# Cross-attention layer followed by a routed and shared mixture of experts

A Trainium2 kernel in raw Bass, and a series of changes to it. Each change is traced through the code, then its result is given.

The kernel walks 64 blocks of 128 tokens as 32 units of two blocks, in software-pipelined steps that run attention, choose four of 32 experts per token and scatter token rows into per-expert pages in `lists`. In this first phase each row of `pay` holds 256 normalised values, a routing weight and a destination index. A second phase loads 128-row tiles back into the same `pay` bytes, runs the expert named in `tab` and scatters weighted results into `expert_out`; a third adds the shared expert and stores. TensorE, VectorE, ScalarE, GpSimd and the SyncE queue each have their own instruction stream, ordered by counting semaphores. On VectorE, `link` chains dependent instructions by raising a semaphore on each one and waiting for it.

## The inputs

The reference program's inputs, by name, type and shape:

~~~text
x: float32 [64, 128, 256]
ctx_768: float32 [64, 128, 192]
mask_BxS2_bk0: bool [64, 128]
L0_xattn_ln_x_g: float32 [192]
L0_xattn_ln_x_b: float32 [192]
L0_xattn_ln_l_g: float32 [256]
L0_xattn_ln_l_b: float32 [256]
L0_xattn_qn_g: float32 [64]
L0_xattn_kn_g: float32 [64]
L0_xattn_Wq: float32 [256, 256]
L0_xattn_Wkv: float32 [512, 192]
L0_xattn_Wlkv: float32 [512, 256]
L0_xattn_Wo: float32 [256, 256]
L0_xattn_bo: float32 [256]
L0_ffn_router_weight: float32 [32, 256]
L0_ffn_router_bias: float32 [32]
L0_ffn_gate_w: float32 [32, 128, 256]
L0_ffn_up_w: float32 [32, 128, 256]
L0_ffn_down_w: float32 [32, 256, 128]
L0_ffn_shared_gate_w: float32 [256, 256]
L0_ffn_shared_up_w: float32 [256, 256]
L0_ffn_shared_down_w: float32 [256, 256]
~~~

## The kernel

This version passes the check below. Parts that the changes do not touch are left out, as marked.

~~~python
import concourse.bass as bass
from concourse import mybir
from contextlib import ExitStack
P = 128
NB, D, DC = 64, 256, 192
H, DH = 4, 64
E, I, TOPK, NG = 32, 128, 4, 4
UNITS = NB // 2
T = NB * P
ROW = D + 2
TILES = (T * TOPK + E * (P - 1)) // P
SLOTS = 8
TILES = -(-TILES // SLOTS) * SLOTS
FILL = 4
NPT = -(-TILES // P)
KC = DC - P
LN_EPS, RMS_EPS = 1e-5, 1e-8
SCALE, ROUTE_SCALE = DH ** -0.5, 2.5
NEG = 1e30
BIG = 3e38
NOWHERE = T * TOPK + 7
class Unit:
    def __init__(self, i, par):
        self.i, self.par = i, par
        self.n = 2 * i + par
    def __add__(self, d):
        q, r = divmod(self.par + d, 2)
        return Unit(self.i + q, r)
    def exists(self):
        return not isinstance(self.n, int) or 0 <= self.n < UNITS
def ge(eng, sem, value):
    if isinstance(value, int) and value <= 0:
        return
    eng.wait_ge(sem, value)
def upto(value, cap):
    return min(value, cap) if isinstance(value, int) else value
def at(start, n):
    return slice(start, start + n) if isinstance(start, int) else bass.ds(start, n)
def steps_of_phase_a(eng, step, peeled=4):
    for s in range(4):
        step(Unit(s // 2, s % 2))
    with eng.Fori(2, (UNITS + 2 - peeled) // 2) as i:
        step(Unit(i, 0))
        step(Unit(i, 1))
    for s in range(UNITS + 2 - peeled, UNITS + 2):
        step(Unit(s // 2, s % 2))
def steps_of_phase_c(eng, step):
    for s in range(2):
        step(Unit(0, s))
    with eng.Fori(1, UNITS // 2 - 1) as i:
        step(Unit(i, 0))
        step(Unit(i, 1))
    for s in range(UNITS - 2, UNITS + 1):
        step(Unit(s // 2, s % 2))
RSQRT_STEPS = 8
N_LINKS = 4 + RSQRT_STEPS
G_LINKS, C_LINKS, R_LINKS = 8, 16, 26
H_LINKS = 12
K_LINKS = 1 + RSQRT_STEPS
BLANK_UNIT = 16 * 2 * TOPK // FILL
CONSTS = 23
MADE = 16
def build(nc, x, ctx, mask, ln_x_g, ln_x_b, ln_l_g, ln_l_b, qn_g, kn_g, wq, wkv, wlkv, wo, bo,
          rw, rb, gate, up, down, sgate, sup, sdown, out):
    fp32, bf16, i32, u8 = mybir.dt.float32, mybir.dt.bfloat16, mybir.dt.int32, mybir.dt.uint8
    ALU, ACT, AX = mybir.AluOpType, mybir.ActivationFunctionType, mybir.AxisListType.X
    lists = nc.dram_tensor("lists", [TILES * P, ROW], fp32).ap()
    expert_out = nc.dram_tensor("expert_out", [T * TOPK, D], fp32).ap()
    tile_table = nc.dram_tensor("tile_table", [NPT * P], i32).ap()
    with ExitStack() as c:
        def sb(name, shape, dt=fp32):
            return c.enter_context(nc.sbuf_tensor(name, shape, dt))
        def pb(name, shape):
            return c.enter_context(nc.psum_tensor(name, shape, fp32))
        def sem(name):
            return c.enter_context(nc.semaphore(name))
        x1 = sb("x1", [P, NB, D])
        mr = sb("mr", [P, NB, 2])
        ident = sb("ident", [P, P])
        w_sg = sb("w_sg", [P, 2, 2 * P])
        w_su = sb("w_su", [P, 2, 2 * P])
        w_sd = sb("w_sd", [P, 2, D])
        arena = sb("arena", [P, E * 3 * D])
# ... lines 84 to 114 left out
        vv = part(4 * 2, H, DH + 1)
        wj = part(2, TOPK, E)
        assert used[0] <= E * 3 * D
        w_gu = arena[:, 0:E * 2 * D].rearrange("p (e k n) -> p e k n", e=E, k=2)
        w_dn = arena[:, E * 2 * D:E * 3 * D].rearrange("p (e n) -> p e n", e=E)
        pay = sb("pay", [P, 4, TOPK, ROW])
        mask_u8 = sb("mask_u8", [1, 2, 2, P], u8)
        mask_row = sb("mask_row", [1, 2, 2, 2, 2 * P], bf16)
# ... lines 123 to 149 left out
        chosen = sb("chosen", [P, 2, 2, E], bf16)
        wts = sb("wts", [P, 2, E])
        wsum = sb("wsum", [P, 2])
        before = sb("before", [P, 2, E], bf16)
        kept = sb("kept", [P, 1, E])
# ... lines 155 to 162 left out
        later = sb("later", [P, 2, E])
        history = sb("history", [P, UNITS, E])
        code = sb("code", [P, 2, E])
        code2 = sb("code2", [P, 2, E])
        c8 = sb("c8", [P, 2, 8])
        w4 = sb("w4", [P, 2, TOPK])
        slot = sb("slot", [P, 2, 2, TOPK], i32)
        place = sb("place", [P, 2, TOPK], i32)
        first = sb("first", [P, NPT])
        page_e = sb("page_e", [P, NPT])
        page_i = sb("page_i", [P, NPT], i32)
        tab_pc = sb("tab_pc", [P, NPT], i32)
        tab = sb("tab", [1, NPT * P], i32)
        hist_j = sb("hist_j", [P, UNITS * E], bf16)
        pad = sb("pad", [P, FILL, ROW])
        ones_e = sb("ones_e", [P, E])
        dest = sb("dest", [P, SLOTS, 2], i32)
        ps = [pb(f"ps{n}", [P, 512]) for n in range(5)]
        psS = pb("psS", [P, 2, 2, 2 * P])
        psO = pb("psO", [P, 512])
        consts = sem("consts")
        made = sem("made")
        gains = sem("gains")
        loaded = [sem("loaded0"), sem("loaded1")]
        mask_ready = sem("mask_ready")
        hats, xhat = sem("hats"), sem("xhat")
        t_x, t_c, t_k, t_q, t_n = sem("t_x"), sem("t_c"), sem("t_k"), sem("t_q"), sem("t_n")
        e_x, e_c, e_k, e_q, e_n = sem("e_x"), sem("e_c"), sem("e_k"), sem("e_q"), sem("e_n")
        pa_full, pb_full, pc_full = sem("pa_full"), sem("pb_full"), sem("pc_full")
        pa_free, pb_free, pc_free = sem("pa_free"), sem("pb_free"), sem("pc_free")
        sq_full, ss_done, scaled = sem("sq_full"), sem("ss_done"), [sem("scaled0"), sem("scaled1")]
        s_full, m_done, exp_done = sem("s_full"), sem("m_done"), sem("exp_done")
        pt_full, pt_ev = sem("pt_full"), sem("pt_ev")
        pv_full, on_done, ot_full, ot_ev = sem("pv_full"), sem("on_done"), sem("ot_full"), sem("ot_ev")
        y_full, y_done = sem("y_full"), sem("y_done")
        pay_x, lg_full, lg_exp = sem("pay_x"), sem("lg_full"), sem("lg_exp")
        ch_done, pos_full = sem("ch_done"), sem("pos_full")
        before_done = sem("before_done")
        rows_ready = sem("rows_ready")
        scat = [sem("scat0"), sem("scat1")]
        dI, dK, dN, dR, dS = sem("dI"), sem("dK"), sem("dN"), sem("dR"), sem("dS")
        q3, qH = sem("q3"), sem("qH")
        placed = sem("placed")
        biased = sem("biased")
        ranks_read = sem("ranks_read")
        table_made = sem("table_made")
        table_out, table_in = sem("table_out"), sem("table_in")
        dB = sem("dB")
        blank = [sem("blank0"), sem("blank1")]
        blank_start = sem("blank_start")
        weights_e = sem("weights_e")
        rows = pay.rearrange("p a k n -> p (a k) n")
        xs = [rows[:, n, :] for n in range(SLOTS)]
        yy = [rows[:, SLOTS + n, 0:D] for n in range(SLOTS)]
        flat_p = pad.rearrange("p k n -> p (k n)")
        xsT = flat_p[:, 0:2 * D].rearrange("p (b n) -> p b n", b=2)
        w_now = [flat_p[:, 2 * D:4 * D].rearrange("p (k n) -> p k n", k=2),
                 hist_j[:, :].bitcast(fp32).rearrange("p (k n) -> p k n", k=2)]
        flat_h = history.rearrange("p u e -> p (u e)")
        sg = flat_h[:, 0:4 * I].rearrange("p (b n) -> p b n", b=4)
        hh = flat_h[:, 4 * I:8 * I].rearrange("p (b n) -> p b n", b=4)
        xs_in = [sem(f"xs_in{n}") for n in range(SLOTS)]
        dest_kept, w_ready = sem("dest_kept"), sem("w_ready")
        xst_full, xst_ev, gu_full = sem("xst_full"), sem("xst_ev"), sem("gu_full")
        sg_done, hh_done = sem("sg_done"), sem("hh_done")
        dn_full, yy_done = sem("dn_full"), sem("yy_done")
        y_out = [sem(f"y_out{n}") for n in range(SLOTS)]
        er_in = [sem("er_in0"), sem("er_in1")]
# ... lines 231 to 234 left out
        block = c.enter_context(nc.Block())
        def apart(eng, sem, value):
            if isinstance(value, int):
                return ge(eng, sem, value)
            value = eng.to_reg(value)
            eng.wait_ge(made, MADE)
            eng.wait_ge(sem, value)
        def scaling(j):
            return (nqk[:, j, :].rearrange("p (g d) -> p g d", d=DH), raw[:, j, :].rearrange("p (g d) -> p g d", d=DH),
                    rq[:, 12 * j:12 * j + 12].rearrange("p (g o) -> p g o", o=1).to_broadcast([P, 12, DH]))
        def arrived(t, n):
            return 16 * (t // SLOTS + 1) if isinstance(t, int) else 16 // SLOTS * (t - n) + 16
        def left(t, n):
            return 16 * (t // SLOTS) if isinstance(t, int) else 16 // SLOTS * (t - n)
# ... lines 249 to 257 left out
        def col(v, a, b):
            return v[a:b].rearrange("(p o) -> p o", o=1)
        def wide(v):
            return v.rearrange("(a n) -> a n", a=1).to_broadcast([P, v.shape[0]])
        er = arena[:, 0:2 * 2 * TOPK * D].rearrange("p (a j k n) -> p a j k n", a=2, j=2, k=TOPK)
        used[0] = 2 * 2 * TOPK * D
        n1h = part(2, 2, D)
        ncT = part(2, 2, D)
# ... lines 266 to 269 left out
        def _(sp):
# ... lines 271 to 288 left out
            def load(u):
                apart(sp, hats, u.n - 1)
                apart(sp, mask_ready, u.n - 1)
                sp.dma_start(x1[:, at(2 * u.n, 2), :],
                             x[at(2 * u.n, 2)].rearrange("j p n -> p j n")).then_inc(loaded[u.par], 16)
                sp.dma_start(c_in[:, u.par], ctx[at(2 * u.n, 2)].rearrange("j p n -> p j n"))\
                  .then_inc(loaded[u.par], 16)
                sp.dma_start(mask_u8[0:1, u.par], mask[0:1, at(2 * u.n, 2), :])\
                  .then_inc(loaded[u.par], 16)
            def blank_pages(at_page, n, signal):
                for m in range(0, n, FILL):
                    sp.dma_start(lists[at((at_page + m) * P, FILL * P), :].rearrange("(k p) n -> p k n", p=P),
                                 pad[:, :, :]).then_inc(signal, 16)
            def blank_unit(u):
                apart(sp, blank[u.par], BLANK_UNIT * u.i)
                blank_pages(2 * TOPK * u.n + E, 2 * TOPK, blank[u.par])
            def step(s):
                if (s + 3).exists():
                    load(s + 3)
                if s.exists():
                    blank_unit(s)
            load(Unit(0, 0))
            load(Unit(0, 1))
            sp.wait_ge(made, MADE)
            blank_pages(0, E, blank_start)
            load(Unit(1, 0))
            steps_of_phase_a(sp, step, peeled=6)
            sp.wait_ge(y_done, NB)
            sp.wait_ge(rows_ready, UNITS)
            for k in range(2):
                for which, w in ((0, gate), (1, up)):
                    sp.dma_start(w_gu[:, :, k, which * I:(which + 1) * I], w[:, k]).then_inc(weights_e, 16)
            sp.dma_start(w_dn, down).then_inc(weights_e, 16)
            sp.wait_ge(table_made, 1)
            sp.dma_start(tile_table.rearrange("(c p) -> p c", p=P), tab_pc[:, :]).then_inc(table_out, 16)
            sp.wait_ge(table_out, 16)
            sp.dma_start(tab[0:1, :], tile_table.rearrange("(a n) -> a n", a=1)).then_inc(table_in, 16)
            sp.wait_ge(table_in, 16)
            sp.wait_ge(scat[0], 16 * 8 * UNITS // 2)
            sp.wait_ge(scat[1], 16 * 8 * UNITS // 2)
            for par in range(2):
                sp.wait_ge(blank[par], BLANK_UNIT * UNITS // 2)
            def load_tile(t, n):
                if not (isinstance(t, int) and t < SLOTS):
                    apart(sp, xst_full, t - SLOTS + 1)
                    apart(sp, dest_kept, t - SLOTS + 1)
                sp.dma_start(xs[n], lists[at(t * P, P), :]).then_inc(xs_in[n], 16)
            for n in range(SLOTS):
                load_tile(n, n)
            with sp.Fori(SLOTS, TILES - SLOTS + 1, SLOTS) as t:
                for n in range(SLOTS):
                    load_tile(t + n, n)
            for n in range(SLOTS):
                sp.wait_ge(y_out[n], 16 * (TILES // SLOTS))
            sp.wait_ge(dn_full, TILES)
            er_d = expert_out.rearrange("(b p k) n -> p b k n", p=P, k=TOPK)
            out_d = out.rearrange("b p n -> p b n")
            def load_er(u):
                apart(sp, dC, u.n - 1)
                sp.dma_start(er[:, u.par], er_d[:, at(2 * u.n, 2)]).then_inc(er_in[u.par], 16)
            load_er(Unit(0, 0))
            load_er(Unit(0, 1))
            load_er(Unit(1, 0))
            load_er(Unit(1, 1))
            with sp.Fori(2, UNITS // 2) as i:
                load_er(Unit(i, 0))
                load_er(Unit(i, 1))
        @block.gpsimd
        def _(pool):
            pool.memset(ident[:, :], 0.0).then_inc(q3, 1)
            pool.memset(tri[:, :], 0.0).then_inc(q3, 1)
            pool.memset(ones_sq[:, :], 1.0).then_inc(made, 1)
            pool.memset(ones_row[:, :], 1.0).then_inc(made, 1)
            pool.memset(ones_e[:, :], 1.0).then_inc(made, 1)
            pool.memset(mask_row[:, :, :, :, :], 0.0).then_inc(q3, 1)
            pool.memset(vv[:, :, :, :], 1.0).then_inc(made, 1)
            pool.memset(before[:, :, :], 0.0).then_inc(made, 1)
# ... lines 366 to 372 left out
            pool.iota(first[:, :], pattern=[[P * P, NPT]], base=0, channel_multiplier=P,
                      allow_small_or_imprecise_dtypes=True).then_inc(made, 1)
            pool.iota(place[:, :, :], pattern=[[P * TOPK, 2], [1, TOPK]], base=0,
                      channel_multiplier=TOPK).then_inc(made, 1)
            pool.wait_ge(q3, 3)
            pool.affine_select(out=ident[:, :], in_=ident[:, :], compare_op=ALU.not_equal, fill=1.0,
                               base=0, pattern=[[-1, P]], channel_multiplier=1).then_inc(made, 1)
# ... lines 380 to 382 left out
            def mask_bias(u):
                apart(pool, loaded[u.par], 48 * (u.i + 1))
                apart(pool, s_full, 2 * (u.n - 1))
                pool.tensor_scalar(mask_row[0:1, u.par, :, 0, 0:P], mask_u8[0:1, u.par], NEG, -NEG,
                                   ALU.mult, ALU.add)
                pool.tensor_scalar(mask_row[0:1, u.par, :, 1, 0:P], mask_u8[0:1, u.par], NEG, -NEG,
                                   ALU.mult, ALU.add).then_inc(mask_ready, 1)
            def head_norms(u):
                v, g, h, t, y = ss[:, 0:12], hy[:, 0, :], hy[:, 1, :], hy[:, 2, :], rq[:, 0:12]
                n = [0]
                def link(ins):
                    n[0] += 1
                    ins.then_inc(qH, 1)
                    apart(pool, qH, H_LINKS * u.n + n[0])
                apart(pool, ss_done, 2 * u.n + 1)
                link(pool.tensor_scalar(v, v, 1.0 / DH, RMS_EPS * RMS_EPS, ALU.mult, ALU.max))
                link(pool.tensor_scalar(g.bitcast(i32), v.bitcast(i32), -0.5, float(0x5f3759df), ALU.mult, ALU.add))
                link(pool.tensor_tensor(h, g, g, ALU.mult))
                link(pool.tensor_tensor(h, h, v, ALU.mult))
                link(pool.tensor_scalar(t, h, -10.0 / 3.0, None, ALU.add))
                link(pool.tensor_tensor(t, t, h, ALU.mult))
                link(pool.tensor_scalar(t, t, 5.0, None, ALU.add))
                link(pool.tensor_tensor(g, t, g, ALU.mult))
                link(pool.tensor_tensor(h, g, g, ALU.mult))
                link(pool.tensor_tensor(h, h, v, ALU.mult))
                link(pool.tensor_scalar(h, h, -27.0 / 1024.0, 9.0 / 16.0, ALU.mult, ALU.add))
                link(pool.tensor_tensor(y, h, g, ALU.mult))
                assert n[0] == H_LINKS
            def scale_first(u):
                head_norms(u)
                apart(pool, pb_free, 2 * u.n + 1)
                apart(pool, t_q, u.n)
                pool.tensor_tensor(*scaling(0), ALU.mult).then_inc(scaled[0], 1)
            def add_bias(u):
                apart(pool, hats, u.n + 1)
                xu = x1[:, at(2 * u.n, 2), :]
                pool.tensor_tensor(xu, xu, bo_b[:, :].rearrange("p (o n) -> p o n", o=1).to_broadcast([P, 2, D]),
                                   ALU.add).then_inc(biased, 1)
            def places(u):
                apart(pool, pay_x, 2 * u.n + 2)
                apart(pool, placed, 2 * u.n)
                pool.tensor_copy(pay[:, 2 * u.par:2 * u.par + 2, :, D + 1:ROW].bitcast(i32),
                                 place[:, :, :].rearrange("p j (k o) -> p j k o", o=1)).then_inc(placed, 1)
                apart(pool, placed, 2 * u.n + 1)
                pool.tensor_scalar(place[:, :, :], place[:, :, :], float(2 * P * TOPK), None, ALU.add)\
                    .then_inc(placed, 1)
            def scatter(u):
                apart(pool, rows_ready, u.n + 1)
                if isinstance(u.n, int) and u.n == 0:
                    pool.wait_ge(blank_start, 16 * E // FILL)
                apart(pool, blank[u.par], BLANK_UNIT * (u.i + 1))
                for j in range(2):
                    for k in range(TOPK):
                        pool.indirect_dma_start(
                            lists, bass.IndirectOffsetOnAxis(ap=slot[:, u.par, j, k:k + 1], axis=0),
                            pay[:, 2 * u.par + j, k, :], None).then_inc(scat[u.par], 16)
            def step(s):
                if (s + 1).exists():
                    scale_first(s + 1)
                if (s + 2).exists():
                    add_bias(s + 2)
                if (s + -2).exists():
                    places(s + -2)
                if (s + 2).exists():
                    mask_bias(s + 2)
                if (s + -2).exists():
                    scatter(s + -2)
            mask_bias(Unit(0, 0))
            mask_bias(Unit(0, 1))
            scale_first(Unit(0, 0))
            add_bias(Unit(0, 0))
            add_bias(Unit(0, 1))
            steps_of_phase_a(pool, step)
            def keep_dest(t, n):
                apart(pool, xs_in[n], arrived(t, n))
                apart(pool, y_out[n], left(t, n))
                pool.tensor_copy(dest[:, n, :], xs[n][:, D:ROW].bitcast(i32)).then_inc(dest_kept, 1)
            def scatter_tile(t, n):
                apart(pool, dest_kept, t + 1)
                apart(pool, yy_done, t + 1)
                pool.indirect_dma_start(
                    expert_out, bass.IndirectOffsetOnAxis(ap=dest[:, n, 1:2], axis=0),
                    yy[n], None, bounds_check=T * TOPK - 1, oob_is_err=False).then_inc(y_out[n], 16)
            for t in range(SLOTS):
                keep_dest(t, t)
                if t >= 4:
                    scatter_tile(t - 4, t - 4)
            with pool.Fori(SLOTS, TILES - SLOTS + 1, SLOTS) as t:
                for n in range(SLOTS):
                    keep_dest(t + n, n)
                    scatter_tile(t + (n - 4), (n - 4) % SLOTS)
            for t in range(TILES - 4, TILES):
                scatter_tile(t, t % SLOTS)
        @block.tensor
        def _(pe):
# ... lines 478 to 493 left out
            def turn_n1(u):
                pe.wait_ge(pay_x, 2 * u.n + 2)
                pe.wait_ge(e_x, upto(u.n + 3, UNITS))
                pe.wait_ge(e_k, upto(2 * u.n + 4, NB))
                ge(pe, e_n, u.n)
                for j in range(2):
                    for k in range(2):
                        m = pe.transpose(ps[0][:, k * D + j * P:k * D + (j + 1) * P],
                                         pay[:, 2 * u.par + j, 0, k * P:(k + 1) * P], ident[:, :])
                m.then_inc(t_n, 1)
            def project_q(u, j):
# ... lines 505 to 603 left out
            def positions(u):
                pe.wait_ge(ch_done, u.n + 1)
                pe.wait_ge(lg_exp, upto(u.n + 1, UNITS))
                pe.wait_ge(pc_free, upto(2 * u.n + 8, NB))
                pe.wait_ge(before_done, u.n + 1)
# ... lines 609 to 616 left out
            def step(s):
                a, cc, r = s + 1, s + -1, s + -2
                if s.exists():
                    scores(s, 0)
                if a.exists():
                    project_q(a, 0)
                    project_kv(a, 0)
                if s.exists():
                    turn_probs(s, 0)
                if a.exists():
                    project_q(a, 1)
                if s.exists():
                    scores(s, 1)
                if a.exists():
                    project_kv(a, 1)
                if s.exists():
                    mix_values(s, 0)
                    turn_probs(s, 1)
                    turn_o(s, 0)
                if r.exists():
                    positions(r)
                if a.exists():
                    turn_k(a, 0)
                if s.exists():
                    mix_values(s, 1)
                    out_proj(s, 0)
                if cc.exists():
                    turn_n1(cc)
                if s.exists():
                    turn_o(s, 1)
                if a.exists():
                    turn_k(a, 1)
                if cc.exists():
                    logits(cc)
                if a.exists():
                    turn_q(a)
                if s.exists():
                    out_proj(s, 1)
                if (s + 2).exists():
                    turn_inputs(s + 2)
# ... lines 657 to 664 left out
            steps_of_phase_a(pe, step)
            pe.wait_ge(rows_ready, UNITS)
            pe.wait_ge(table_in, 16)
            pe.wait_ge(weights_e, 16 * 5)
# ... lines 669 to 690 left out
            def expert(t):
                return pe.value_load(tab[0:1, at(t, 1)], min_val=0, max_val=E - 1)
# ... lines 693 to 738 left out
            def step(s):
                if s.exists():
                    shared_up(s, 0)
                if (s + -1).exists():
                    shared_down(s + -1)
                if (s + 1).exists():
                    shared_turn(s + 1)
                if s.exists():
                    shared_up(s, 1)
# ... lines 748 to 750 left out
        def _(act):
# ... lines 752 to 765 left out
            def rows_to_scatter(u, j):
                if j == 0:
                    act.wait_ge(dN, N_LINKS * (u.n + 4))
                    ge(act, scat[u.par], 128 * u.i)
                act.activation(pay[:, 2 * u.par + j, :, 0:D], x1[:, at(2 * u.n + j, 1), :].to_broadcast([P, TOPK, D]),
                               ACT.Identity, bias=nb[:, 4 + j:5 + j], scale=ra[:, 4 + j:5 + j]).then_inc(pay_x, 1)
            def inputs(u):
# ... lines 773 to 815 left out
            def o_copy(u, j):
                b = 2 * u.n + j
                act.wait_ge(ot_full, b + 1)
                ge(act, y_full, b)
                act.activation(oT, psO[:, 0:D], ACT.Copy).then_inc(ot_ev, 1)
            def n1_copy(u):
                act.wait_ge(t_n, u.n + 1)
                ge(act, lg_full, u.n)
                act.activation(n1T.rearrange("p k n -> p (k n)"), ps[0][:, :], ACT.Copy).then_inc(e_n, 1)
            def logit_exp(u):
                act.wait_ge(lg_full, u.n + 1)
                ge(act, ch_done, u.n)
                act.activation(esc[:, :, :].rearrange("p j e -> p (j e)"), ps[4][:, D:D + 2 * E], ACT.Exp,
                               scale=-1.0).then_inc(lg_exp, 1)
            def k_copy(u, j):
                act.wait_ge(t_k, 2 * u.n + j + 1)
                ge(act, s_full, 2 * (u.n - 2) + j + 1)
                act.activation(kT[:, 2 * u.par + j].rearrange("p k n -> p (k n)"), ps[1 - j][:, :], ACT.Copy)\
                   .then_inc(e_k, 1)
            def q_copy(u):
                act.wait_ge(t_q, u.n + 1)
                act.activation(qT[:, u.par].rearrange("p k j n -> p (k j n)"), ps[1][:, :], ACT.Copy,
                               scale=gqk[:, 0:1]).then_inc(e_q, 1)
            def step(s):
                a, cc = s + 1, s + -1
                if s.exists():
                    exps(s, 0)
                if a.exists():
                    projected_q(a, 0)
                    projected_kv(a, 0)
                if s.exists():
                    probs_copy(s, 0)
                if (s + 2).exists():
                    normalise(s + 2)
                if a.exists():
                    projected_q(a, 1)
                if cc.exists():
                    rows_to_scatter(cc, 0)
                if s.exists():
                    exps(s, 1)
                if a.exists():
                    projected_kv(a, 1)
                if s.exists():
                    probs_copy(s, 1)
                    o_copy(s, 0)
                if cc.exists():
                    rows_to_scatter(cc, 1)
                if a.exists():
                    k_copy(a, 0)
                if cc.exists():
                    n1_copy(cc)
                if s.exists():
                    o_copy(s, 1)
                if a.exists():
                    k_copy(a, 1)
                if cc.exists():
                    logit_exp(cc)
                if a.exists():
                    q_copy(a)
                if (s + 2).exists():
                    inputs(s + 2)
# ... lines 877 to 896 left out
            def gate_silu(t, n):
                act.wait_ge(gu_full, t + 1)
                ge(act, hh_done, t - 3)
                act.activation(sg[:, n % 4, :], ps[2 + n % 2][:, 0:P], ACT.Silu).then_inc(sg_done, 1)
            def expert(t):
                return act.value_load(tab[0:1, at(t, 1)], min_val=0, max_val=E - 1)
# ... lines 903 to 920 left out
            def turned(u):
                act.wait_ge(nt_full, u.n + 1)
                ge(act, sgu_full, 2 * (u.n - 1))
                act.activation(ncT[:, u.par].rearrange("p k n -> p (k n)"), ps[0][:, :], ACT.Copy).then_inc(nt_ev, 1)
            def shared_silu(u, mm):
                act.wait_ge(sgu_full, 2 * u.n + mm + 1)
                ge(act, sh_done, 2 * (u.n - 2) + mm + 1)
                act.activation(shs[:, u.par, mm, :], ps[1 + 2 * mm][:, 0:D], ACT.Silu).then_inc(ssg_done, 1)
            def store(u):
                act.wait_ge(res_done, 2 * u.n + 2)
                act.dma_start(out_d[:, at(2 * u.n, 2), :], res[:, u.par]).then_inc(stored[u.par], 16)
            def step(s):
                if s.exists():
                    shared_silu(s, 0)
                if (s + 1).exists():
                    turned(s + 1)
                if s.exists():
                    shared_silu(s, 1)
                if (s + -1).exists():
                    store(s + -1)
            turned(Unit(0, 0))
            steps_of_phase_c(act, step)
            for s in stored:
                act.wait_ge(s, 16 * UNITS // 2)
        @block.vector
        def _(dve):
            dve.wait_ge(consts, 16 * CONSTS)
            dve.wait_ge(made, MADE)
            def chain(order, per_unit, u):
                n = [0]
                def link(ins, before_plain=False):
                    n[0] += 1
                    ins.then_inc(order, 1)
                    (apart if before_plain else ge)(dve, order, per_unit * u.n + n[0])
                return link, n
            dve.tensor_tensor(gqk[:, 0:1], gqk[:, 1:2], gqk[:, 2:3], ALU.mult).then_inc(gains, 1)
            dve.wait_ge(gains, 1)
            dve.tensor_scalar(gqk[:, 0:1], gqk[:, 0:1], SCALE, None, ALU.mult).then_inc(gains, 1)
            dve.wait_ge(gains, 2)
            def parts_of(run):
                return run.exists(), (run + -3).exists()
            def input_statistics(run):
                apart(dve, loaded[run.par], 48 * (run.i + 1))
                for j in range(2):
                    dve.bn_stats(stats[:, j, :], x1[:, at(2 * run.n + j, 1), :].rearrange("p a n -> p (a n)"))
                    m = dve.bn_stats(stats[:, 2 + j, :], c_in[:, run.par, j, :])
                m.then_inc(dI, 1)
            def x1_statistics(run):
                link, n = chain(dN, N_LINKS, run)
                new, old = parts_of(run)
                if old:
                    u = run + -3
                    apart(dve, y_done, 2 * u.n + 2)
                    for j in range(2):
                        m = dve.bn_stats(stats[:, 4 + j, :], x1[:, at(2 * u.n + j, 1), :].rearrange("p a n -> p (a n)"))
# ... lines 976 to 978 left out
                if new:
                    apart(dve, dI, run.n + 1)
                for j in range(0 if new else 4, 6 if old else 4):
                    m = dve.bn_aggr(mv[:, j, :], stats[:, j, :])
                link(m)
            def deviations(run):
# ... lines 985 to 989 left out
                lo, hi = 2 if new else 4, 6 if old else 4
                link(dve.tensor_scalar(va[:, lo:hi], mv[:, lo:hi, 1], LN_EPS, None, ALU.add))
                lo = 0 if new else 4
                ge(dve, hats, upto(run.n, UNITS))
                ge(dve, pay_x, 2 * (run.n - 3))
                rsqrt(link, ra[:, lo:hi], va[:, lo:hi], ry[:, lo:hi], rt[:, lo:hi])
# ... lines 996 to 1001 left out
            def square_sums(u, j):
                b = 2 * u.n + j
                dve.wait_ge(sq_full, b + 1)
                ge(dve, scaled[j], u.n)
                dve.tensor_reduce(ss[:, 12 * j:12 * j + 12], sq[:, j, :].rearrange("p (g d) -> p g d", d=DH), AX, ALU.add)\
                   .then_inc(ss_done, 1)
            def maxima(u, j):
                b = 2 * u.n + j
                dve.wait_ge(s_full, b + 1)
                ge(dve, exp_done, b - 1)
                dve.tensor_reduce(nmax[:, j, :], psS[:, :, :, :].rearrange("p r k n -> p (r k) n"), AX, ALU.max,
                                  negate=True).then_inc(m_done, 1)
            def normalise_o(u, j):
# ... lines 1015 to 1017 left out
                o = psO[:, 0:H * (DH + 1)].rearrange("p (g d) -> p g d", d=DH + 1)
                dve.reciprocal(rden[:, :], o[:, :, DH]).then_inc(dS, 1)
                dve.wait_ge(dS, b + 1)
                dve.tensor_tensor(o_n.rearrange("p (k r d) -> p r k d", k=2, r=2),
                                  o[:, :, 0:DH].rearrange("p (r k) d -> p r k d", k=2),
                                  rden[:, :].rearrange("p (r k o) -> p r k o", k=2, o=1).to_broadcast([P, 2, 2, DH]),
                                  ALU.mult).then_inc(on_done, 1)
            def residual(u, j):
# ... lines 1026 to 1040 left out
            def choose_groups(u):
                link, n = chain(dR, R_LINKS, u)
                dve.wait_ge(lg_exp, u.n + 1)
                link(dve.tensor_scalar(esc[:, :, :], esc[:, :, :], 1.0, None, ALU.add))
                link(dve.reciprocal(sc[:, :, :], esc[:, :, :]))
                link(dve.tensor_tensor(sfc[:, :, :], sc[:, :, :], rb_b[:, :, :].to_broadcast([P, 2, E]), ALU.add), True)
                for j in range(2):
                    for g in range(NG):
# ... lines 1049 to 1054 left out
                for j in range(2):
                    m = dve.match_replace(gr[:, j, :], m8[:, j, :], gs[:, j, :], -BIG)
                link(m)
                link(dve.tensor_tensor(gm[:, :, :], gr[:, :, 0:NG], gs[:, :, 0:NG], ALU.not_equal))
            def choose_experts(u):
                link, n = chain(dR, R_LINKS, u)
                n[0] = G_LINKS
                for j in range(2):
                    m = dve.tensor_tensor(t36[:, j, 0:E].rearrange("p (g e) -> p g e", g=NG),
                                          sfc[:, j, :].rearrange("p (g e) -> p g e", g=NG),
                                          gm[:, j, :].rearrange("p (g o) -> p g o", o=1).to_broadcast([P, NG, E // NG]),
                                          ALU.mult)
                link(m, True)
                for j in range(2):
                    m = dve.max(n8[:, j, :], t36[:, j, :])
                link(m, True)
                for j in range(2):
                    m = dve.match_replace(r36[:, j, :], n8[:, j, :], t36[:, j, :], -BIG)
                link(m)
                ge(dve, pos_full, u.n)
                link(dve.tensor_tensor(chosen[:, u.par], r36[:, :, 0:E], t36[:, :, 0:E], ALU.not_equal))
                dve.tensor_tensor(before[:, 1 - u.par, :], before[:, u.par, :], chosen[:, u.par, 0, :], ALU.add)\
                   .then_inc(ch_done, 1)
                link(dve.tensor_tensor(wts[:, :, :], chosen[:, u.par], sc[:, :, :], ALU.mult))
                dve.tensor_tensor(before[:, 1 - u.par, :], before[:, 1 - u.par, :], chosen[:, u.par, 1, :], ALU.add)\
                   .then_inc(before_done, 1)
                link(dve.tensor_reduce(wsum[:, :], wts[:, :, :], AX, ALU.add))
                link(dve.tensor_scalar(wsum[:, :], wsum[:, :], 1e-20, None, ALU.add))
                link(dve.reciprocal(wsum[:, :], wsum[:, :]))
                assert n[0] == C_LINKS, n[0]
            def read_ranks(u):
                dve.wait_ge(pos_full, u.n + 1)
                rank = ps[4][:, D + 2 * E:D + 4 * E].rearrange("p (j e) -> p j e", j=2)
                both = [P, 2, E]
                dve.tensor_tensor(later[:, :, :], rank, kept[:, :, :].to_broadcast(both), ALU.is_ge)
                dve.scalar_tensor_tensor(code[:, :, :], rank, 1.0, off[:, :, :].to_broadcast(both), ALU.add, ALU.add)
                dve.tensor_scalar(need_i[:, :], ps[4][:, D + 4 * E:D + 5 * E], float(P - 1), None, ALU.add)\
                   .then_inc(ranks_read, 1)
            def assign(u):
                link, n = chain(dR, R_LINKS, u)
                n[0] = C_LINKS
                both = [P, 2, E]
                dve.wait_ge(ranks_read, u.n + 1)
                link(dve.tensor_scalar(need[:, 0, :], need_i[:, :], 7, 7, ALU.logical_shift_right, ALU.logical_shift_left))
                link(dve.tensor_tensor(new[:, :, :], need[:, :, :], kept[:, :, :], ALU.subtract))
                link(dve.tensor_tensor_scan(given[:, u.par, :], ones_e[:, :], new[:, 0, :],
                                            given[:, 1 - u.par, E - 1:E], ALU.mult, ALU.add))
                link(dve.tensor_tensor(off_n[:, :, :], given[:, u.par:u.par + 1, :], need[:, :, :], ALU.subtract))
                link(dve.tensor_tensor(delta[:, :, :], off_n[:, :, :], off[:, :, :], ALU.subtract))
                dve.tensor_tensor(later[:, :, :], later[:, :, :], delta[:, :, :].to_broadcast(both), ALU.mult)
                link(dve.scalar_tensor_tensor(moved[:, :, :], new[:, :, :], 0.0, delta[:, :, :], ALU.is_gt, ALU.mult))
                dve.tensor_tensor(code[:, :, :], code[:, :, :], later[:, :, :], ALU.add)
                dve.tensor_tensor(off[:, :, :], off[:, :, :], moved[:, :, :], ALU.add)
                dve.tensor_copy(kept[:, :, :], need[:, :, :])
                link(dve.tensor_copy(history[:, at(u.n, 1), :], given[:, u.par:u.par + 1, :]))
                link(dve.tensor_tensor(code2[:, :, :], code[:, :, :], chosen[:, u.par], ALU.mult), True)
                for j in range(2):
                    m = dve.max(c8[:, j, :], code2[:, j, :])
                link(m)
                for j in range(2):
                    for k in range(TOPK):
                        m = dve.scalar_tensor_tensor(wj[:, j, k, :], code2[:, j, :], c8[:, j, k:k + 1], wts[:, j, :],
                                                     ALU.is_equal, ALU.mult, accum_out=w4[:, j, k:k + 1])
                link(m)
                dve.tensor_scalar(slot[:, u.par], c8[:, :, 0:TOPK], -1.0, None, ALU.add)
                for j in range(2):
                    m = dve.tensor_scalar(pay[:, 2 * u.par + j, :, D:D + 1],
                                          w4[:, j, :].rearrange("p (k o) -> p k o", o=1), wsum[:, j:j + 1], ROUTE_SCALE,
                                          ALU.mult, ALU.mult)
                m.then_inc(rows_ready, 1)
                assert n[0] == R_LINKS, n[0]
            def step(s):
                a, r = s + 1, s + -2
                run = s + 2
                if s.exists():
                    maxima(s, 0)
                if any(parts_of(run)):
                    x1_statistics(run)
                    deviations(run)
                if a.exists():
                    square_sums(a, 0)
                if r.exists():
                    choose_groups(r)
                if s.exists():
                    maxima(s, 1)
                if r.exists():
                    choose_experts(r)
                if a.exists():
                    square_sums(a, 1)
                if s.exists():
                    normalise_o(s, 0)
                if a.exists():
                    scale_second(a)
                if r.exists():
                    read_ranks(r)
                if s.exists():
                    residual(s, 0)
                    normalise_o(s, 1)
                if (s + 3).exists():
                    input_statistics(s + 3)
                if r.exists():
                    assign(r)
                if s.exists():
                    residual(s, 1)
# ... lines 1159 to 1173 left out
            dve.wait_ge(dB, NPT + 1)
            dve.tensor_scalar(tab_pc[:, :], page_i[:, :], E - 1, None, ALU.bitwise_and).then_inc(table_made, 1)
            def hidden(t, n):
                dve.wait_ge(sg_done, t + 1)
                ge(dve, dn_full, t - 3)
                dve.tensor_tensor(hh[:, n % 4, :], sg[:, n % 4, :], ps[2 + n % 2][:, P:2 * P], ALU.mult)\
                   .then_inc(hh_done, 1)
            dbank = [psS[:, 0].rearrange("p a n -> p (a n)"), psS[:, 1].rearrange("p a n -> p (a n)")]
            def weigh_result(t, n):
                dve.wait_ge(dn_full, t + 1)
                dve.wait_ge(dest_kept, t + 1)
                ge(dve, y_out[n], left(t, n))
                dve.tensor_scalar(yy[n], dbank[n % 2][:, 0:D], dest[:, n, 0:1].bitcast(fp32), None, ALU.mult)\
                   .then_inc(yy_done, 1)
            def tile_step(t, n):
                if not isinstance(t, int) or t < TILES:
                    hidden(t, n)
                if not isinstance(t, int) or t >= 1:
                    weigh_result(t + -1, (n - 1) % SLOTS)
# ... lines 1193 to 1225 left out
            def step(s):
                if s.exists():
                    shared_hidden(s, 0)
                if (s + -1).exists():
                    sum_rows(s + -1)
                if s.exists():
                    shared_hidden(s, 1)
                if (s + -1).exists():
                    add_shared(s + -1)
                if (s + 2).exists():
                    norm_again(s + 2)
# ... lines 1237 to 1240 left out
def kernel(x, ctx_768, mask_BxS2_bk0, L0_xattn_ln_x_g, L0_xattn_ln_x_b, L0_xattn_ln_l_g, L0_xattn_ln_l_b,
# ... lines 1242 to 1247 left out
    def by_chunk(w):
        return np.asarray(w).transpose(2, 0, 1).reshape(2, P, E, I).transpose(1, 0, 2, 3)
# ... lines 1250 to 1262 left out
    args = [nc.dram_tensor(f"in_{k}", v.shape, mybir.dt.from_np(v.dtype), kind="ExternalInput").ap()
            for k, v in arrays.items()]
    out = nc.dram_tensor("out_0", (NB, P, D), mybir.dt.float32, kind="ExternalOutput").ap()
# ... lines 1266 to 1270 left out
~~~

## The check

Each version is built for the chip and then run in the instruction-level simulator with its race detector on. The run must end, and the outputs must be finite and agree with the reference within bounds. A version can fail by a data race (a PSUM bank conflict among them), a semaphore race, a deadlock, NaN or inf, wrong values, a read of memory that it has not written, or a refusal by the build. The simulator fills memory that was never written with NaN and refuses most reads of bytes that still belong to an earlier tile.

## Change 1, to the kernel above

~~~diff
--- before.py
+++ after.py
@@ -54,7 +54,7 @@
         step(Unit(s // 2, s % 2))
 RSQRT_STEPS = 8
 N_LINKS = 4 + RSQRT_STEPS
-G_LINKS, C_LINKS, R_LINKS = 8, 16, 26
+G_LINKS, C_LINKS, R_LINKS = 8, 13, 23
 H_LINKS = 12
 K_LINKS = 1 + RSQRT_STEPS
 BLANK_UNIT = 16 * 2 * TOPK // FILL
@@ -201,7 +201,7 @@
         rows_ready = sem("rows_ready")
         scat = [sem("scat0"), sem("scat1")]
         dI, dK, dN, dR, dS = sem("dI"), sem("dK"), sem("dN"), sem("dR"), sem("dS")
-        q3, qH = sem("q3"), sem("qH")
+        q3, qH, weighed = sem("q3"), sem("qH"), sem("weighed")
         placed = sem("placed")
         biased = sem("biased")
         ranks_read = sem("ranks_read")
@@ -315,6 +315,7 @@
             steps_of_phase_a(sp, step, peeled=6)
             sp.wait_ge(y_done, NB)
             sp.wait_ge(rows_ready, UNITS)
+            sp.wait_ge(weighed, UNITS)
             for k in range(2):
                 for which, w in ((0, gate), (1, up)):
                     sp.dma_start(w_gu[:, :, k, which * I:(which + 1) * I], w[:, k]).then_inc(weights_e, 16)
@@ -426,7 +427,14 @@
                 apart(pool, placed, 2 * u.n + 1)
                 pool.tensor_scalar(place[:, :, :], place[:, :, :], float(2 * P * TOPK), None, ALU.add)\
                     .then_inc(placed, 1)
+            def weights(u):
+                apart(pool, dR, R_LINKS * (u.n + 1))
+                pool.tensor_tensor(pay[:, 2 * u.par:2 * u.par + 2, :, D:D + 1],
+                                   w4[:, :, :].rearrange("p j (k o) -> p j k o", o=1),
+                                   wsum[:, :].rearrange("p (j k o) -> p j k o", k=1, o=1).to_broadcast([P, 2, TOPK, 1]),
+                                   ALU.mult).then_inc(weighed, 1)
             def scatter(u):
+                apart(pool, weighed, u.n + 1)
                 apart(pool, rows_ready, u.n + 1)
                 if isinstance(u.n, int) and u.n == 0:
                     pool.wait_ge(blank_start, 16 * E // FILL)
@@ -446,6 +454,7 @@
                 if (s + 2).exists():
                     mask_bias(s + 2)
                 if (s + -2).exists():
+                    weights(s + -2)
                     scatter(s + -2)
             mask_bias(Unit(0, 0))
             mask_bias(Unit(0, 1))
@@ -1078,9 +1087,6 @@
                 link(dve.tensor_tensor(wts[:, :, :], chosen[:, u.par], sc[:, :, :], ALU.mult))
                 dve.tensor_tensor(before[:, 1 - u.par, :], before[:, 1 - u.par, :], chosen[:, u.par, 1, :], ALU.add)\
                    .then_inc(before_done, 1)
-                link(dve.tensor_reduce(wsum[:, :], wts[:, :, :], AX, ALU.add))
-                link(dve.tensor_scalar(wsum[:, :], wsum[:, :], 1e-20, None, ALU.add))
-                link(dve.reciprocal(wsum[:, :], wsum[:, :]))
                 assert n[0] == C_LINKS, n[0]
             def read_ranks(u):
                 dve.wait_ge(pos_full, u.n + 1)
@@ -1116,12 +1122,7 @@
                         m = dve.scalar_tensor_tensor(wj[:, j, k, :], code2[:, j, :], c8[:, j, k:k + 1], wts[:, j, :],
                                                      ALU.is_equal, ALU.mult, accum_out=w4[:, j, k:k + 1])
                 link(m)
-                dve.tensor_scalar(slot[:, u.par], c8[:, :, 0:TOPK], -1.0, None, ALU.add)
-                for j in range(2):
-                    m = dve.tensor_scalar(pay[:, 2 * u.par + j, :, D:D + 1],
-                                          w4[:, j, :].rearrange("p (k o) -> p k o", o=1), wsum[:, j:j + 1], ROUTE_SCALE,
-                                          ALU.mult, ALU.mult)
-                m.then_inc(rows_ready, 1)
+                dve.tensor_scalar(slot[:, u.par], c8[:, :, 0:TOPK], -1.0, None, ALU.add).then_inc(rows_ready, 1)
                 assert n[0] == R_LINKS, n[0]
             def step(s):
                 a, r = s + 1, s + -2
~~~

The change removes the three `wsum` links from `choose_experts` and replaces VectorE's write of the weight column of `pay` with a gpsimd function `weights`, called before `scatter` and signalled by `weighed`. Two things are to be checked: whether `wsum` holds the scaled reciprocal of the current unit's sum when `weights` reads it, and whether `w4` stays unchanged until `weights` has read it.

The three instructions that filled `wsum` were the reduce of `wts`, the `1e-20` add and the reciprocal in `choose_experts`; the diff deletes all three. `assign`, printed whole, now ends with the write of `slot`, and none of its instructions has `wsum` as output. `sb("wsum", [P, 2])` only allocates. In gpsimd's `step(2)`, `weights(Unit(0, 0))` waits for `dR` at 23, which the 13 links up to `choose_experts` and the ten of `assign` deliver. It then multiplies by the two floats of `wsum` on each partition, which have not been written. That read fails the check; a chip would multiply by leftover bytes.

`w4` is filled by `accum_out` in the 23rd link, so the first unit's value is there. Its next rewrite belongs to the second unit, whereas the unwritten read comes with the first.

A second fault is that `ROUTE_SCALE`, 2.5, left with the deleted `pay` instructions, and `weights` multiplies only `w4` by `wsum`. Output values are compared after the run, so the read of `wsum` is met first.

Verdict: it reads memory that it has not written, or goes out of bounds.

Result: the version read memory that it had not written, or went out of bounds.

~~~text
RuntimeError: Attempt to read data for sbuf tensor wsum (id: 52) accessed memory that's uninitialized
~~~

## Change 2, to the kernel above

~~~diff
--- before.py
+++ after.py
@@ -1116,12 +1116,7 @@
                         m = dve.scalar_tensor_tensor(wj[:, j, k, :], code2[:, j, :], c8[:, j, k:k + 1], wts[:, j, :],
                                                      ALU.is_equal, ALU.mult, accum_out=w4[:, j, k:k + 1])
                 link(m)
-                dve.tensor_scalar(slot[:, u.par], c8[:, :, 0:TOPK], -1.0, None, ALU.add)
-                for j in range(2):
-                    m = dve.tensor_scalar(pay[:, 2 * u.par + j, :, D:D + 1],
-                                          w4[:, j, :].rearrange("p (k o) -> p k o", o=1), wsum[:, j:j + 1], ROUTE_SCALE,
-                                          ALU.mult, ALU.mult)
-                m.then_inc(rows_ready, 1)
+                dve.tensor_scalar(slot[:, u.par], c8[:, :, 0:TOPK], -1.0, None, ALU.add).then_inc(rows_ready, 1)
                 assert n[0] == R_LINKS, n[0]
             def step(s):
                 a, r = s + 1, s + -2
~~~

The change removes the two VectorE instructions that write column `D` of `pay` at the end of `assign` and moves the `rows_ready` increment to the write of `slot`. Two things are to be checked: whether the `rows_ready` increment still follows every VectorE access its waiters rely on, and whether every column of `pay` that `scatter` sends holds the current unit's value.

The write of `slot` stands behind all 26 links, and the last of them waits until the `wj` and `w4` writes have completed. `rows_ready` now rises when `slot` itself completes, still once per unit, so 32 times. `scatter` needs `slot` from VectorE, and the SyncE queue needs `wj`, which shares the arena, to be finished before it loads weights. Both accesses are covered, so this place holds.

`scatter` sends `pay[:, 2 * u.par + j, k, :]`, which is `ROW` = 258 floats per partition. Columns 0 to 255 come from `rows_to_scatter` on ScalarE, and column 257 comes from `places` on gpsimd. Column 256, `D:D + 1`, was the output of the two deleted VectorE instructions, one for each `j`.

In gpsimd's `step(2)`, `scatter(Unit(0, 0))` passes its waits and its first indirect DMA reads `pay[:, 0, 0, :]`, with 257 columns written and column 256 not. The read of `pay` fails there. On a chip, leftover bytes would travel as the routing weight that `weigh_result` later multiplies by.

Verdict: it reads memory that it has not written, or goes out of bounds.

Result: the version read memory that it had not written, or went out of bounds.

~~~text
RuntimeError: Attempt to read data for sbuf tensor pay (id: 13) accessed memory that's partially uninitialized
~~~

## Change 3, to the kernel above

~~~diff
--- before.py
+++ after.py
@@ -54,7 +54,7 @@
         step(Unit(s // 2, s % 2))
 RSQRT_STEPS = 8
 N_LINKS = 4 + RSQRT_STEPS
-G_LINKS, C_LINKS, R_LINKS = 8, 16, 26
+G_LINKS, C_LINKS, R_LINKS = 8, 13, 23
 H_LINKS = 12
 K_LINKS = 1 + RSQRT_STEPS
 BLANK_UNIT = 16 * 2 * TOPK // FILL
@@ -201,7 +201,7 @@
         rows_ready = sem("rows_ready")
         scat = [sem("scat0"), sem("scat1")]
         dI, dK, dN, dR, dS = sem("dI"), sem("dK"), sem("dN"), sem("dR"), sem("dS")
-        q3, qH = sem("q3"), sem("qH")
+        q3, qH, weighed = sem("q3"), sem("qH"), sem("weighed")
         placed = sem("placed")
         biased = sem("biased")
         ranks_read = sem("ranks_read")
@@ -315,6 +315,7 @@
             steps_of_phase_a(sp, step, peeled=6)
             sp.wait_ge(y_done, NB)
             sp.wait_ge(rows_ready, UNITS)
+            sp.wait_ge(weighed, UNITS)
             for k in range(2):
                 for which, w in ((0, gate), (1, up)):
                     sp.dma_start(w_gu[:, :, k, which * I:(which + 1) * I], w[:, k]).then_inc(weights_e, 16)
@@ -426,7 +427,14 @@
                 apart(pool, placed, 2 * u.n + 1)
                 pool.tensor_scalar(place[:, :, :], place[:, :, :], float(2 * P * TOPK), None, ALU.add)\
                     .then_inc(placed, 1)
+            def weights(u):
+                apart(pool, dR, R_LINKS * (u.n + 1))
+                pool.tensor_tensor(pay[:, 2 * u.par:2 * u.par + 2, :, D:D + 1],
+                                   w4[:, :, :].rearrange("p j (k o) -> p j k o", o=1),
+                                   wsum[:, :].rearrange("p (j k o) -> p j k o", k=1, o=1).to_broadcast([P, 2, TOPK, 1]),
+                                   ALU.mult).then_inc(weighed, 1)
             def scatter(u):
+                apart(pool, weighed, u.n + 1)
                 apart(pool, rows_ready, u.n + 1)
                 if isinstance(u.n, int) and u.n == 0:
                     pool.wait_ge(blank_start, 16 * E // FILL)
@@ -446,6 +454,7 @@
                 if (s + 2).exists():
                     mask_bias(s + 2)
                 if (s + -2).exists():
+                    weights(s + -2)
                     scatter(s + -2)
             mask_bias(Unit(0, 0))
             mask_bias(Unit(0, 1))
@@ -1078,9 +1087,6 @@
                 link(dve.tensor_tensor(wts[:, :, :], chosen[:, u.par], sc[:, :, :], ALU.mult))
                 dve.tensor_tensor(before[:, 1 - u.par, :], before[:, 1 - u.par, :], chosen[:, u.par, 1, :], ALU.add)\
                    .then_inc(before_done, 1)
-                link(dve.tensor_reduce(wsum[:, :], wts[:, :, :], AX, ALU.add))
-                link(dve.tensor_scalar(wsum[:, :], wsum[:, :], 1e-20, None, ALU.add))
-                link(dve.reciprocal(wsum[:, :], wsum[:, :]))
                 assert n[0] == C_LINKS, n[0]
             def read_ranks(u):
                 dve.wait_ge(pos_full, u.n + 1)
@@ -1095,8 +1101,12 @@
                 n[0] = C_LINKS
                 both = [P, 2, E]
                 dve.wait_ge(ranks_read, u.n + 1)
+                ge(dve, weighed, u.n)
+                dve.tensor_reduce(wsum[:, :], wts[:, :, :], AX, ALU.add)
                 link(dve.tensor_scalar(need[:, 0, :], need_i[:, :], 7, 7, ALU.logical_shift_right, ALU.logical_shift_left))
+                dve.tensor_scalar(wsum[:, :], wsum[:, :], 1e-20, 1.0 / ROUTE_SCALE, ALU.add, ALU.mult)
                 link(dve.tensor_tensor(new[:, :, :], need[:, :, :], kept[:, :, :], ALU.subtract))
+                dve.reciprocal(wsum[:, :], wsum[:, :])
                 link(dve.tensor_tensor_scan(given[:, u.par, :], ones_e[:, :], new[:, 0, :],
                                             given[:, 1 - u.par, E - 1:E], ALU.mult, ALU.add))
                 link(dve.tensor_tensor(off_n[:, :, :], given[:, u.par:u.par + 1, :], need[:, :, :], ALU.subtract))
@@ -1116,12 +1126,7 @@
                         m = dve.scalar_tensor_tensor(wj[:, j, k, :], code2[:, j, :], c8[:, j, k:k + 1], wts[:, j, :],
                                                      ALU.is_equal, ALU.mult, accum_out=w4[:, j, k:k + 1])
                 link(m)
-                dve.tensor_scalar(slot[:, u.par], c8[:, :, 0:TOPK], -1.0, None, ALU.add)
-                for j in range(2):
-                    m = dve.tensor_scalar(pay[:, 2 * u.par + j, :, D:D + 1],
-                                          w4[:, j, :].rearrange("p (k o) -> p k o", o=1), wsum[:, j:j + 1], ROUTE_SCALE,
-                                          ALU.mult, ALU.mult)
-                m.then_inc(rows_ready, 1)
+                dve.tensor_scalar(slot[:, u.par], c8[:, :, 0:TOPK], -1.0, None, ALU.add).then_inc(rows_ready, 1)
                 assert n[0] == R_LINKS, n[0]
             def step(s):
                 a, r = s + 1, s + -2
~~~

The change moves the `wsum` computation from `choose_experts` into `assign`, between its links, and moves the write of the weight column of `pay` to a gpsimd function `weights`, signalled by `weighed`. Two things are to be checked: whether each `wsum` instruction finishes before the next one reads its result, and whether `wsum` and `w4` are rewritten only after `weights` has read them.

The `wsum` sequence is reduce, linked write of `need`, add and multiply, linked write of `new`, reciprocal. Each neighbouring pair is separated by another VectorE instruction and by `link`'s wait for its completion. The Trainium skill's page "VectorE: DVE Perf Modes" states that either removes the stale read, so each step reads finished data. The result is 1 / ((sum + 1e-20) / 2.5), which is the old reciprocal times `ROUTE_SCALE`.

`weights` waits for `dR` at 23 * (u.n + 1). The reciprocal precedes the linked scan, and the 23rd link writes `w4`, so both inputs are complete. The next `assign` runs `ge(dve, weighed, u.n)` before it rewrites either, and the 32 calls of `weights` each raise `weighed` once on completion. Every earlier read has therefore ended.

For column `D` of `pay`, `places` first waits for `pay_x`, and `rows_to_scatter` raises it only after `scat[u.par]` reaches 128 * u.i. The previous DMAs of that parity are done before `weights` writes. `scatter` waits for `weighed` at u.n + 1, so it sends the new weight.

Verdict: it passes the check.

Result: the version passed the check.

## Change 4, on top of change 3

~~~diff
--- before.py
+++ after.py
@@ -315,7 +315,6 @@
             steps_of_phase_a(sp, step, peeled=6)
             sp.wait_ge(y_done, NB)
             sp.wait_ge(rows_ready, UNITS)
-            sp.wait_ge(weighed, UNITS)
             for k in range(2):
                 for which, w in ((0, gate), (1, up)):
                     sp.dma_start(w_gu[:, :, k, which * I:(which + 1) * I], w[:, k]).then_inc(weights_e, 16)
~~~

The change removes the SyncE queue's wait for `weighed` to reach `UNITS` ahead of the expert weight loads. Two things are to be checked: whether the loads into `w_gu` and `w_dn` touch no bytes that `weights` may still be reading or writing, and whether the remaining waits keep `load_tile` from overwriting `pay` before `weights` and `scatter` have finished with it.

`w_gu` and `w_dn` are slices of `arena`. `weights` reads `w4` and `wsum` and writes `pay`, and each of these three is its own `sb` allocation beside `arena`. The loads therefore share no byte with `weights`. The weighting scratch that does come from `part` is `wj`, which VectorE writes. Its link has completed before `slot` is written, and `slot` raises `rows_ready`. The line `sp.wait_ge(rows_ready, UNITS)` stays, so all 32 units have finished with `wj` before the first load is issued.

`xs` is a view of `pay`, so `load_tile` overwrites the scattered rows. Ahead of it stand `sp.wait_ge(scat[0], 16 * 8 * UNITS // 2)` and the same wait on `scat[1]`, each for 2048. One unit adds eight DMAs of 16, or 128, and each parity has 16 units, so 2048 is reached only when every one of those DMAs has completed.

Each `scatter` begins with `apart(pool, weighed, u.n + 1)`, so its DMAs are issued after that unit's `weights` has completed. The two `scat` waits thus imply 32 finished `weights` and keep `load_tile` behind them.

Verdict: it passes the check.

Result: the version passed the check.
